# A change to a kernel

A Trainium2 kernel in Tile for eight cores. Each change is traced through the code before it is run; then its result is given, and at the end why.

## The inputs

From the reference program:

~~~python
kernel_name = 'mk_flamingo_gated_d1_seqx_r8_fe298c'
~~~

The reference program's inputs, by name, type and shape, before any split over the cores:

~~~text
x: bfloat16 [32, 56, 256]
ctx_2048: bfloat16 [32, 1500, 256]
g_xattn: bfloat16 [1]
g_ffn: bfloat16 [1]
L0_xattn_Wq: bfloat16 [256, 256]
L0_xattn_Wk: bfloat16 [256, 256]
L0_xattn_Wv: bfloat16 [256, 256]
L0_ffn_W_gate: bfloat16 [16, 256]
L0_ffn_W_qkv: bfloat16 [768, 256]
~~~

## The kernel

This version passes the check below.

~~~python
import concourse.bass as bass
import concourse.tile as tile
from concourse import mybir
BF = mybir.dt.bfloat16
F32 = mybir.dt.float32
U32 = mybir.dt.uint32
ACTF = mybir.ActivationFunctionType
ALU = mybir.AluOpType
AX = mybir.AxisListType
ENG = mybir.EngineType
NB = 4
NT = 56
D = 256
CT = 125
NCH = 12
NC = NB * NCH
GROUPS = [(4 * i, 4) for i in range(12)]
NG = len(GROUPS)
LOC = {}
for _g, (_a, _n) in enumerate(GROUPS):
    for _k in range(_n):
        LOC[_a + _k] = (_g, _k)
SC8 = 8 ** -0.5
SUM_LO, SUM_HI = 2.0 ** -60, 2.0 ** 60
GS = 18
def input_shard_spec():
    ax = ("core_a", "core_b", "hbm")
    return {"x": (ax, None, None), "ctx_2048": (ax, None, None)}
def kernel(tc, ins, outs):
    with tc.manual_schedule(engines={ENG.PE, ENG.Activation, ENG.DVE, ENG.Pool}):
        body(tc, ins, outs)
def body(tc, ins, outs):
    nc = tc.nc
    x, ctx = ins["x"], ins["ctx_2048"]
    out = outs[0]
    Wq, Wk, Wv = ins["L0_xattn_Wq"], ins["L0_xattn_Wk"], ins["L0_xattn_Wv"]
    Wg, Wqkv = ins["L0_ffn_W_gate"], ins["L0_ffn_W_qkv"]
    with (
        tc.sbuf_pool(name="const", bufs=1) as cp,
        tc.sbuf_pool(name="work", bufs=2) as wp,
        tc.psum_pool(name="ps_s", bufs=3) as psS,
        tc.psum_pool(name="ps_x", bufs=1) as psX,
        tc.psum_pool(name="ps_y", bufs=1) as psY,
    ):
        nc.scalar.preload_act_table_set("natural_log_exp_and_others")
        ident = cp.tile([128, 128], BF, name="ident")
        nc.gpsimd.memset(ident[:], 1.0)
        nc.gpsimd.affine_select(out=ident[:], in_=ident[:], pattern=[[-1, 128]], compare_op=ALU.is_equal,
                                fill=0.0, base=0, channel_multiplier=1)
        ctT = [cp.tile([128, 2, 512], BF, name=f"ctT{G}") for G in range(NG)]
        xx = cp.tile([128, 2, D], BF, name="xx")
        xt = [xx[:, p] for p in range(2)]
        w_r = cp.tile([128, 2, 2, D], BF, name="w_r")
        wq_n = cp.tile([128, 2, D], BF, name="wq_n")
        wkvT = cp.tile([128, 2, 4, 128], BF, name="wkvT")
        wqT = cp.tile([128, 2, 2, 128], BF, name="wqT")
        w2T = cp.tile([128, 2, 6, 128], BF, name="w2T")
        wgT = cp.tile([128, 2, 16], BF, name="wgT")
        gx = cp.tile([128, 2], BF, name="gx")
        nc.vector.memset(xx[:], 0.0)
        warm = cp.tile([128, 512], BF, name="warm")
        nc.vector.memset(warm[:], 0.0)
        x_v = x[:].rearrange("(p b) n d -> b n p d", b=2)
        ctx_f = ctx[:].rearrange("b n d -> (b n) d")
        c_s = [500 * G // 16 * 16 for G in range(NG)]
        def load_ctx(G):
            nc.sync.dma_start_transpose(out=ctT[G][:], in_=ctx_f[c_s[G]:c_s[G] + 512])
        nc.scalar.dma_start(out=xx[0:NT], in_=x_v[0])
        nc.scalar.dma_start(out=xx[64:64 + NT], in_=x_v[1])
        nc.scalar.dma_start(out=wq_n[:], in_=Wq[:].rearrange("(h i) c -> i h c", i=128))
        load_ctx(0)
        nc.sync.dma_start_transpose(out=w_r[:, 0], in_=Wk[:])
        nc.sync.dma_start_transpose(out=w_r[:, 1], in_=Wv[:])
        nc.gpsimd.dma_start(out=gx[:, 0:1], in_=ins["g_xattn"][:].unsqueeze(0).to_broadcast([128, 1]))
        nc.gpsimd.dma_start(out=gx[:, 1:2], in_=ins["g_ffn"][:].unsqueeze(0).to_broadcast([128, 1]))
        for G in range(1, NG):
            load_ctx(G)
        nc.sync.dma_start_transpose(out=w2T[:].rearrange("p c k n -> p c (k n)"), in_=Wqkv[:])
        nc.sync.dma_start_transpose(out=wgT[:], in_=Wg[:])
        eps6 = cp.tile([128, 1], F32, name="eps6")
        nc.vector.memset(eps6[:], 1e-6)
        eps5 = cp.tile([128, 1], F32, name="eps5")
        nc.vector.memset(eps5[:], 1e-5)
        bm4 = cp.tile([128, 2, 2], BF, name="bm4")
        bm16 = cp.tile([128, 8], BF, name="bm16")
        with nc.allow_low_precision(reason="exact 0/1 masks"):
            nc.vector.tensor_reduce(bm4[:], ident[:].rearrange("p (j g d i) -> p g i j d", j=4, g=2, i=2), AX.XY, ALU.add)
            nc.vector.tensor_reduce(bm16[:], ident[:].rearrange("p (a d) -> p a d", a=8), AX.X, ALU.add)
        kT = [cp.tile([128, 2, n, 128], BF, name=f"kT{g}") for g, (_, n) in enumerate(GROUPS)]
        kv = [cp.tile([CT, n, 32, GS], BF, name=f"kv{g}") for g, (_, n) in enumerate(GROUPS)]
        for g in range(NG):
            nc.vector.memset(kv[g][:, :, 16:32, 16:17], 1.0)
        NP = 5
        P = [cp.tile([128, 32, 64], BF, name=f"P{i}") for i in range(NP)]
        for t in P:
            nc.gpsimd.memset(t[:, :, NT:64], 0.0)
        for g in range(NG):
            nc.gpsimd.memset(kT[g][:, :, :, CT:128], 0.0)
        bm4f = cp.tile([128, 4, NT], BF, name="bm4f")
        nc.gpsimd.tensor_copy(bm4f[:], bm4[:].rearrange("p g i -> p (g i)").unsqueeze(2).to_broadcast([128, 4, NT]))
        bm16f = cp.tile([128, 8, NT], BF, name="bm16f")
        nc.gpsimd.tensor_copy(bm16f[:], bm16[:].unsqueeze(2).to_broadcast([128, 8, NT]))
        qbd = [cp.tile([128, 2, 4, NT], BF, name=f"qbd{b}") for b in range(NB)]
        att = [cp.tile([128, 32, 8], F32, name=f"att{p}") for p in range(2)]
        for p in range(2):
            nc.gpsimd.memset(att[p][:], 0.0)
        acc = [cp.tile([128, 16, 17], F32, name=f"acc{b}") for b in range(NB)]
        def S_(shape, dt, nm):
            return psS.tile(shape, dt, name=nm, tag="s")
        def X(shape, dt, nm):
            return psX.tile(shape, dt, name=nm, tag="x")
        def Y(shape, dt, nm):
            return psY.tile(shape, dt, name=nm, tag="y")
        def warm_up(ps, n):
            for _ in range(n):
                nc.tensor.matmul(ps[:], ident[:], warm[:], start=True, stop=True, skip_group_check=True)
        def heat(ps, n=1):
            for _ in range(n):
                nc.tensor.matmul(ps, warm[:, 0:ps.shape[0]], warm[:], start=True, stop=True, skip_group_check=True)
        wps = Y([128, 512], F32, "warm")
        warm_up(wps, 8)
        def rsqrt_(dst, src, scale, epst, n, tag):
            t = wp.tile([128, n], F32, name="rs" + tag)
            p = src.shape[0]
            nc.scalar.activation(t[0:p], src, ACTF.Ln, bias=epst[0:p], scale=scale)
            nc.scalar.activation(dst, t[0:p], ACTF.Exp, scale=-0.5)
        def qpath(p, alloc, evac):
            st = wp.tile([128, 6], F32, name="stq")
            mv = wp.tile([128, 2], F32, name="mvq")
            nc.vector.bn_stats(st[:], xt[p])
            nc.vector.bn_aggr(mv[:], st[:])
            yield
            rstd = wp.tile([128, 1], F32, name="rstdq")
            rsqrt_(rstd[:], mv[:, 1:2], 1.0, eps5, 1, "lnq")
            if p == 1:
                yield
            h = wp.tile([128, D], BF, name="hq")
            nc.vector.tensor_scalar(h[:], xt[p], mv[:, 0:1], rstd[:], ALU.subtract, ALU.mult)
            yield
            ps = alloc([128, 2, 128], BF, "hT")
            for c in range(2):
                nc.tensor.transpose(ps[:, c, :], h[:, 128 * c:128 * c + 128], ident[:])
            hT = wp.tile([128, 2, 128], BF, name="hTq")
            evac(hT[:], ps[:])
            yield
            ps = alloc([128, 2, 8, 8, 2], F32, "qps")
            for c in range(2):
                nc.tensor.matmul(ps[:], hT[:, c, :], wqT[:, :, c], start=(c == 0), stop=(c == 1))
            q = wp.tile([128, 16, 8, 2], F32, name="q_f", bufs=1)
            sq = wp.tile([128, 16, 8, 2], F32, name="q_sq", bufs=1)
            pq = ps[:].rearrange("p h g d i -> p (h g) d i")
            if p == 0:
                nc.scalar.activation(sq[:], pq, ACTF.Square)
                nc.vector.tensor_copy(q[:], pq)
            else:
                nc.vector.tensor_copy(q[:], pq)
                yield
                nc.vector.tensor_tensor(sq[:], q[:], q[:], ALU.mult)
            ss = wp.tile([128, 16, 2], F32, name="q_ss")
            nc.vector.tensor_reduce(ss[:], sq[:].rearrange("p g d i -> p g i d"), AX.X, ALU.add)
            yield
            r = wp.tile([128, 16, 2], F32, name="q_r")
            rsqrt_(r[:].rearrange("p g i -> p (g i)"), ss[:].rearrange("p g i -> p (g i)"), 0.125, eps6, 32, "q")
            yield
            qh = wp.tile([128, 16, 8, 2], BF, name="q_h")
            (nc.vector if p == 0 else nc.gpsimd).tensor_tensor(
                qh[:], q[:], r[:].unsqueeze(2).to_broadcast([128, 16, 8, 2]), ALU.mult)
            yield
            pt = alloc([128, 2, 128], BF, "qT")
            qf = qh[:].rearrange("p g d i -> p (g d i)")
            for c in range(2):
                nc.tensor.transpose(pt[:, c, :], qf[:, 128 * c:128 * c + 128], ident[:])
            qT = wp.tile([128, 2, 128], BF, name="qT_sb")
            evac(qT[:], pt[:])
            for b2 in range(2):
                b = 2 * p + b2
                for c in range(2):
                    nc.vector.tensor_tensor(
                        qbd[b][:, c], qT[:, c, 64 * b2:64 * b2 + NT].unsqueeze(1).to_broadcast([128, 4, NT]),
                        bm4f[:], ALU.mult)
                if b == 0:
                    yield
            yield
        rss, kns = {}, {}
        def ctk(u, c):
            G, k = LOC[u]
            o = 500 * G - c_s[G] + CT * k
            return ctT[G][:, c, o:o + CT]
        def kv_out(u):
            G, k = LOC[u]
            if G not in rss:
                rss[G] = wp.tile([CT, GROUPS[G][1], 16, 2], F32, name="kss", bufs=3)
            return G, k
        def st_KV(u, alloc=None, mode="pool"):
            G, k = kv_out(u)
            ps = (alloc or X)([128, 32, 16], F32, "kvp")
            for c in range(2):
                nc.tensor.matmul(ps[0:CT], ctk(u, c), wkvT[:, c], start=(c == 0), stop=(c == 1))
            kk = kv[G][:, k, 0:16, 0:16]
            sq = wp.tile([CT, 16, 8, 2], F32, name="ksq", bufs=2)
            if mode == "act":
                nc.scalar.activation(sq[:].rearrange("p g d i -> p g (d i)"), ps[0:CT, 0:16], ACTF.Square)
                nc.vector.tensor_copy(kk, ps[0:CT, 0:16])
                nc.vector.tensor_reduce(rss[G][:, k], sq[:].rearrange("p g d i -> p g i d"), AX.X, ALU.add)
                return lambda: nc.scalar.copy(kv[G][:, k, 16:32, 0:16], ps[0:CT, 16:32])
            if mode.startswith("evac"):
                nc.scalar.copy(kv[G][:, k, :, 0:16], ps[0:CT])
            else:
                nc.vector.tensor_copy(kv[G][:, k, :, 0:16], ps[0:CT])
            if mode == "dve":
                sqb = wp.tile([CT, 16, 8, 2], BF, name="ksqb", bufs=1)
                nc.vector.tensor_tensor(sqb[:].rearrange("p g d i -> p g (d i)"), kk, kk, ALU.mult)
                nc.vector.tensor_reduce(rss[G][:, k], sqb[:].rearrange("p g d i -> p g i d"), AX.X, ALU.add)
                return None
            nc.gpsimd.tensor_tensor(sq[:].rearrange("p g d i -> p g (d i)"), kk, kk, ALU.mult)
            if mode.endswith("last"):
                return lambda: nc.vector.tensor_reduce(rss[G][:, k], sq[:].rearrange("p g d i -> p g i d"),
                                                       AX.X, ALU.add)
            t1 = wp.tile([CT, 16, 4, 2], F32, name="kt1", bufs=2)
            nc.gpsimd.tensor_tensor(t1[:], sq[:, :, 0:4], sq[:, :, 4:8], ALU.add)
            t2 = wp.tile([CT, 16, 2, 2], F32, name="kt2", bufs=2)
            nc.gpsimd.tensor_tensor(t2[:], t1[:, :, 0:2], t1[:, :, 2:4], ALU.add)
            nc.gpsimd.tensor_tensor(rss[G][:, k], t2[:, :, 0], t2[:, :, 1], ALU.add)
        def st_KV2(u):
            G, k = kv_out(u)
            ps = S_([128, 2, 512], F32, "kvp2")
            for e in range(2):
                for c in range(2):
                    nc.tensor.matmul(ps[0:CT, e], ctk(u + e, c), wkvT[:, c], start=(c == 0), stop=(c == 1))
            sq = wp.tile([CT, 2, 16, 8, 2], F32, name="ksq2", bufs=2)
            sqf = sq[:].rearrange("p e g d i -> p e g (d i)")
            pv = ps[0:CT].rearrange("p e (g d) -> p e g d", d=16)
            dst = kv[G][:, k:k + 2, :, 0:16]
            def square():
                nc.scalar.activation(sqf, pv[:, :, 0:16], ACTF.Square)
            def square_pool():
                nc.gpsimd.tensor_tensor(sqf, dst[:, :, 0:16], dst[:, :, 0:16], ALU.mult)
            def red():
                nc.vector.tensor_reduce(
                    rss[G][:, k:k + 2].rearrange("p e g i -> p (e g) i"), sq[:].rearrange("p e g d i -> p (e g) i d"),
                    AX.X, ALU.add)
            def keys(eng):
                eng(dst[:, :, 0:16], pv[:, :, 0:16])
            def vals(eng):
                eng(dst[:, :, 16:32], pv[:, :, 16:32])
            return square, square_pool, red, keys, vals
        rts = {}
        lns = {}
        def st_LN(G):
            n = GROUPS[G][1]
            lns[G] = wp.tile([CT, n * 32], F32, name="rsk")
            nc.scalar.activation(lns[G][:], rss[G][:].rearrange("p k g i -> p (k g i)"), ACTF.Ln, bias=eps6[0:CT],
                                 scale=0.125)
        def st_EX(G):
            rts[G] = wp.tile([CT, GROUPS[G][1], 16, 2], BF, name="kr_r", bufs=3)
            nc.scalar.activation(rts[G][:].rearrange("p k g i -> p (k g i)"), lns[G][:], ACTF.Exp, scale=-0.5)
        def st_LE(G):
            st_LN(G)
            st_EX(G)
        def st_mul(G):
            n = GROUPS[G][1]
            kn = wp.tile([CT, n, 16, 8, 2], BF, name="kn", bufs=2)
            kns[G] = kn
            for k in range(n):
                nc.vector.tensor_tensor(
                    kn[:, k], kv[G][:, k, 0:16, 0:16].rearrange("p g (d i) -> p g d i", i=2),
                    rts[G][:, k].unsqueeze(2).to_broadcast([CT, 16, 8, 2]), ALU.mult)
        def st_kT(G, alloc=None, evac=None):
            c0, n = GROUPS[G]
            ps = (alloc or Y)([128, 2, n, 128], BF, "kTp")
            for k in range(n):
                kf = kns[G][:, k].rearrange("p g d i -> p (g d i)")
                for h in range(2):
                    nc.tensor.transpose(ps[:, h, k, 0:CT], kf[:, 128 * h:128 * h + 128], ident[0:CT, 0:CT])
            (evac or nc.vector.tensor_copy)(kT[G][:, :, :, 0:CT], ps[:, :, :, 0:CT])
        pairs = {}
        def st_S(c):
            b = c // NCH
            pr = [psS.tile([128, 2, 512], F32, name="s", tag="s") for _ in range(2)]
            pairs[c] = pr
            for h in range(2):
                for j in range(4):
                    sl = slice(32 * j, 32 * j + 32)
                    nc.tensor.matmul(pr[j // 2][:, j % 2, 224 * h:224 * h + 224], kT[LOC[c][0]][sl, h, LOC[c][1]],
                                     qbd[b][sl, h].rearrange("p a n -> p (a n)"), start=(h == 0), stop=True,
                                     skip_group_check=True)
        def st_E(c, t):
            Pt = P[c % NP]
            nc.scalar.activation(
                Pt[:, 16 * t:16 * t + 16, 0:NT].rearrange("p (j s) n -> p j s n", j=2),
                pairs[c][t][:, :, 0:448].rearrange("p j (s n) -> p j s n", n=NT), ACTF.Exp, scale=SC8)
        def st_PV(c, n=2, alloc=None):
            b = c // NCH
            ps = (alloc or Y)([128, 16, 17], F32, "pv")
            first = True
            for cc in range(c, c + n):
                Pt = P[cc % NP]
                for j in range(4):
                    for h in range(2):
                        for g2 in range(2):
                            sidx = (j * 2 + h) * 2 + g2
                            gp = 8 * h + 2 * j + g2
                            nc.tensor.matmul(ps[:, gp], Pt[0:CT, 2 * sidx:2 * sidx + 2].rearrange("p a n -> p (a n)"),
                                             kv[LOC[cc][0]][:, LOC[cc][1], 16 + gp, 0:17], start=first,
                                             stop=(cc == c + n - 1),
                                             skip_group_check=True)
                            first = False
            if c % NCH == 0:
                nc.vector.tensor_copy(acc[b][:], ps[:])
            else:
                nc.vector.tensor_tensor(acc[b][:], ps[:], acc[b][:], ALU.add)
        def finish(b, redo=False):
            p, b2 = b // 2, b % 2
            rec = wp.tile([128, 16], F32, name="rec")
            nc.vector.reciprocal(rec[:], acc[b][:, :, 16])
            av = att[p][:].rearrange("p (g two) d -> p g two d", two=2)
            for o in range(2):
                nc.vector.tensor_tensor(
                    av[64 * b2:64 * b2 + NT, :, o, :], acc[b][64 * o:64 * o + NT, :, 8 * o:8 * o + 8],
                    rec[64 * o:64 * o + NT].unsqueeze(2).to_broadcast([NT, 16, 8]), ALU.mult)
        tg = cp.tile([128, 2], F32, name="tg")
        cmask = cp.tile([128, 8, NT], BF, name="cmask")
        iota16 = cp.tile([128, 16], F32, name="iota16")
        nident = cp.tile([128, 128], BF, name="nident")
        ebuf = cp.tile([128, 16, 64], BF, name="ebuf")
        vbd = [cp.tile([128, 2, 16], BF, name=f"vbd{b2}") for b2 in range(2)]
        def gates():
            gs = cp.tile([128, 2], F32, name="gs")
            nc.gpsimd.tensor_scalar(gs[:], gx[:], 0.0, 2.0, ALU.is_ge, ALU.mult)
            nc.gpsimd.tensor_scalar(gs[:], gs[:], -1.0, None, ALU.add)
            ga = cp.tile([128, 2], F32, name="ga")
            nc.gpsimd.tensor_tensor(ga[:], gx[:], gs[:], ALU.mult)
            yield
            ge = cp.tile([128, 2], F32, name="ge")
            nc.scalar.activation(ge[:], ga[:], ACTF.Exp, scale=-2.0)
            yield
            gl = cp.tile([128, 2], F32, name="gl")
            nc.scalar.activation(gl[:], ge[:], ACTF.Ln, bias=1.0)
            yield
            gd = cp.tile([128, 2], F32, name="gd")
            nc.scalar.activation(gd[:], gl[:], ACTF.Exp, scale=-1.0)
            yield
            gn = cp.tile([128, 2], F32, name="gn")
            nc.gpsimd.tensor_scalar(gn[:], ge[:], -1.0, 1.0, ALU.mult, ALU.add)
            nc.gpsimd.tensor_tensor(gn[:], gn[:], gs[:], ALU.mult)
            nc.gpsimd.tensor_tensor(tg[:], gn[:], gd[:], ALU.mult)
            yield
        def ffn_memsets():
            nc.gpsimd.memset(cmask[:], 0.0)
            for b2 in range(2):
                sl = slice(64 * b2, 64 * b2 + 64)
                nc.gpsimd.affine_select(out=cmask[sl], in_=cmask[sl], pattern=[[0, 8], [-1, NT]],
                                        compare_op=ALU.is_ge, fill=-1e30, base=0, channel_multiplier=1)
            nc.gpsimd.iota(iota16[:], pattern=[[1, 16]], base=0, channel_multiplier=0,
                           allow_small_or_imprecise_dtypes=True)
            nc.gpsimd.memset(ebuf[:], 0.0)
            nc.gpsimd.memset(rmask[:], 0.0)
            nc.gpsimd.tensor_scalar(nident[:], ident[:], -1.0, None, ALU.mult)
            for b2 in range(2):
                nc.gpsimd.memset(rmask[64 * b2:64 * b2 + NT], 1.0)
                nc.gpsimd.memset(vbd[b2][:], 0.0)
        def ffn(p, redo=False):
            tail = p == 1 or redo
            x1 = wp.tile([128, D], F32, name="x1")
            nc.vector.scalar_tensor_tensor(x1[:], att[p][:].rearrange("p h d -> p (h d)"), tg[:, 0:1], xt[p],
                                           ALU.mult, ALU.add)
            if not tail:
                yield
            st = wp.tile([128, 6], F32, name="stf")
            mv = wp.tile([128, 2], F32, name="mvf")
            nc.vector.bn_stats(st[:], x1[:])
            nc.vector.bn_aggr(mv[:], st[:])
            if not tail:
                yield
            hb = wp.tile([128, D], BF, name="hf")
            nc.vector.tensor_scalar(hb[:], x1[:], mv[:, 0:1], None, ALU.subtract)
            yield
            rstd = wp.tile([128, 1], F32, name="rstdf")
            r25 = wp.tile([128, 1], F32, name="r25")
            hT = wp.tile([128, 2, 128], BF, name="hTf")
            def scale():
                rsqrt_(rstd[:], mv[:, 1:2], 1.0, eps5, 1, "lnf")
                nc.gpsimd.tensor_scalar(r25[:], rstd[:], 0.25, None, ALU.mult)
            def turn_rows():
                ps = (X if tail else Y)([128, 2, 128], BF, "hT")
                for c in range(2):
                    nc.tensor.transpose(ps[:, c, :], hb[:, 128 * c:128 * c + 128], ident[:])
                nc.vector.tensor_copy(hT[:], ps[:])
            for f in (scale, turn_rows) if tail else (turn_rows, scale):
                f()
                yield
            if tail:
                pg = X([128, 16], F32, "pgate")
                pq = Y([128, 2, 128], F32, "pqT")
                pkv = [S_([128, 16, 16], F32, f"pkv{k}") for k in range(2)]
                pat = S_([128, 2, 512], F32, "pa")
                pas = [pat[:, 0, 0:448], None]
            else:
                pgq = Y([128, 272], F32, "pgq")
                pg, pq = pgq[:, 256:272], pgq[:, 0:256].rearrange("p (h n) -> p h n", h=2)
            def mm_gate():
                for c in range(2):
                    nc.tensor.matmul(pg[:], hT[:, c], wgT[:, c], start=(c == 0), stop=(c == 1), skip_group_check=True)
            def mm_q():
                for h in range(2):
                    for c in range(2):
                        nc.tensor.matmul(pq[:, h], w2T[:, c, h], hT[:, c], start=(c == 0), stop=(c == 1),
                                         skip_group_check=True)
            def mm_kv(k):
                for c in range(2):
                    nc.tensor.matmul(pkv[k][:], hT[:, c], w2T[:, c, 2 + 2 * k:4 + 2 * k],
                                     start=(c == 0), stop=(c == 1), skip_group_check=True)
            def mm_mask(h):
                nc.tensor.matmul(pas[h][:], ident[:], cmask[:], start=True, stop=False, skip_group_check=True)
            mm_gate()
            if tail:
                mm_kv(0)
                mm_q()
                mm_kv(1)
                mm_mask(0)
                heat(pat[:, 1], 3)
            else:
                mm_q()
            mx = wp.tile([128, 8], F32, name="mx")
            nc.vector.max(mx[:], pg[:])
            mi = wp.tile([128, 8], U32, name="mi")
            nc.vector.max_index(mi[:], mx[:], pg[:])
            mif = wp.tile([128, 1], F32, name="mif")
            nc.vector.tensor_copy(mif[:], mi[:, 0:1])
            oh = wp.tile([128, 16], F32, name="oh")
            nc.vector.tensor_scalar(oh[:], iota16[:], mif[:], None, ALU.is_equal)
            nmx = wp.tile([128, 1], F32, name="nmx")
            nc.gpsimd.tensor_scalar(nmx[:], mx[:, 0:1], rstd[:], -1.0, ALU.mult, ALU.mult)
            qTf = wp.tile([128, 2, 128], BF, name="qTf")
            (nc.scalar.copy if tail else nc.vector.tensor_copy)(qTf[:], pq[:])
            if not tail:
                lg = wp.tile([128, 16], F32, name="lg")
                nc.vector.tensor_copy(lg[:], pg[:])
                pg = lg
            tmp = wp.tile([128, 2, 16, 16], F32, name="ktmp", bufs=1)
            sel = wp.tile([128, 2, 16], F32, name="sel")
            eg = wp.tile([128, 16], F32, name="eg")
            se = wp.tile([128, 1], F32, name="se")
            krep = wp.tile([128, 8, 16], BF, name="krep")
            top1 = wp.tile([128, 1], F32, name="top1")
            topr = wp.tile([128, 1], F32, name="topr")
            def gate_exp():
                nc.scalar.activation(eg[:], pg[:], ACTF.Exp, bias=nmx[:], scale=rstd[:], accum_out=se[:])
            def pick(k):
                nc.vector.tensor_tensor(tmp[:, k], pkv[k][:].rearrange("p h d -> p d h"),
                                        oh[:].unsqueeze(1).to_broadcast([128, 16, 16]), ALU.mult)
            def fold(k):
                nc.vector.tensor_reduce(sel[:, k], tmp[:, k], AX.X, ALU.add)
            def keys():
                pick(0)
                fold(0)
                nc.vector.tensor_scalar(krep[:], sel[:, 0:1, :].to_broadcast([128, 8, 16]), rstd[:], None, ALU.mult)
            def values():
                nc.vector.reciprocal(top1[:], se[:])
                nc.gpsimd.tensor_tensor(topr[:], top1[:], rstd[:], ALU.mult)
                for b2 in range(2):
                    sl = slice(64 * b2, 64 * b2 + 64)
                    for o in range(2):
                        nc.gpsimd.tensor_scalar(vbd[b2][64 * o:64 * o + 64, o], sel[sl, 1], topr[sl], None, ALU.mult)
            if tail:
                keys()
                yield
                gate_exp()
                yield
            else:
                yield
                gate_exp()
                yield
                pkv = [Y([128, 16, 16], F32, "pkv0"), None]
                mm_kv(0)
                keys()
                yield
            pkT = Y([128, 128], BF, "pkT")
            nc.tensor.transpose(pkT[:], krep[:].rearrange("p a d -> p (a d)"), ident[:])
            if tail:
                pas[1] = X([128, 448], F32, "pa")
                mm_mask(1)
                heat(pat[:, 1], 1)
                pick(1)
            kTs = wp.tile([128, 128], BF, name="kTs")
            nc.vector.tensor_copy(kTs[:], pkT[:])
            kbd = wp.tile([128, 2, 8, NT], BF, name="kbd", bufs=1)
            for b2 in range(2):
                nc.vector.tensor_tensor(
                    kbd[:, b2], kTs[:, 64 * b2:64 * b2 + NT].unsqueeze(1).to_broadcast([128, 8, NT]),
                    bm16f[:], ALU.mult)
            if not tail:
                yield
                pkv[1] = X([128, 16, 16], F32, "pkv1")
                mm_kv(1)
                pick(1)
            fold(1)
            values()
            yield
            amb = wp.tile([128, 2, 8], BF, name="amb")
            ev = ebuf[:].rearrange("p (j two) k -> p j (two k)", two=2)
            eT = wp.tile([128, 8, 128], BF, name="eT", bufs=1)
            es = wp.tile([128, 16], F32, name="es")
            ry = wp.tile([128, 16], F32, name="ry")
            def scores(h):
                for b2 in range(2):
                    sl = slice(64 * b2, 64 * b2 + 64)
                    nc.tensor.matmul(pas[h][sl], qTf[:, h, sl], kbd[:, b2], start=False, stop=True,
                                     skip_group_check=True)
            def row_max(h):
                with nc.allow_low_precision(reason="the softmax is invariant to its shift"):
                    nc.vector.tensor_reduce(amb[:, h], pas[h][:].rearrange("p (h k) -> p h k", k=NT), AX.X, ALU.max)
            def shift(h):
                nc.tensor.matmul(pas[h][:], nident[:], amb[:, h].unsqueeze(2).to_broadcast([128, 8, NT]), start=False,
                                 stop=True, skip_group_check=True)
            def soft(h):
                nc.scalar.activation(ebuf[:, 8 * h:8 * h + 8, 0:NT], pas[h][:].rearrange("p (h k) -> p h k", k=NT),
                                     ACTF.Exp, scale=r25[:])
            def sums(h):
                nc.vector.tensor_reduce(es[:, 8 * h:8 * h + 8], ebuf[:, 8 * h:8 * h + 8, 0:NT], AX.X, ALU.add)
            def turn(h, bank, eng):
                pe = bank([128, 4, 128], BF, "pe")
                for j in range(4):
                    nc.tensor.transpose(pe[:, j], ev[:, 4 * h + j], ident[:])
                eng(eT[:, 4 * h:4 * h + 4], pe[:])
            if tail:
                scores(0)
                scores(1)
                row_max(0)
                row_max(1)
                shift(0)
                soft(0)
                shift(1)
                soft(1)
                yield
                sums(0)
                turn(0, Y, nc.vector.tensor_copy)
                turn(1, S_, nc.scalar.copy)
                sums(1)
            else:
                pas = [None, None]
                def first(h):
                    pas[h] = X([128, 448], F32, "pa")
                    mm_mask(h)
                    scores(h)
                    row_max(h)
                first(0)
                yield
                shift(0)
                yield
                soft(0)
                yield
                first(1)
                yield
                turn(0, Y, nc.vector.tensor_copy)
                sums(0)
                yield
                shift(1)
                yield
                soft(1)
                yield
                turn(1, Y, nc.vector.tensor_copy)
                sums(1)
            nc.vector.reciprocal(ry[:], es[:])
            yield
            py = (S_ if tail else X)([128, 8, 32], F32, "py")
            for j in range(8):
                for b2 in range(2):
                    sl = slice(64 * b2, 64 * b2 + 64)
                    nc.tensor.matmul(py[sl, j], eT[:, j, sl], vbd[b2][:].rearrange("p o e -> p (o e)"),
                                     start=True, stop=True)
            yn = wp.tile([128, 16, 16], F32, name="yn")
            nc.vector.tensor_tensor(yn[:], py[:].rearrange("p j (o e) -> p (j o) e", o=2),
                                    ry[:].unsqueeze(2).to_broadcast([128, 16, 16]), ALU.mult)
            nc.vector.scalar_tensor_tensor(xos[p][:], yn[:].rearrange("p h d -> p (h d)"), tg[:, 1:2], x1[:],
                                           ALU.mult, ALU.add)
            yield
        oks = [cp.tile([128, 2, 2, 16], BF, name=f"oks{p}") for p in range(2)]
        rmask = cp.tile([128, 1], BF, name="rmask")
        cnt = [cp.tile([1, 1], mybir.dt.int32, name=f"cnt{p}") for p in range(2)]
        def check_rows(b):
            s = acc[b][:, :, 16]
            nc.gpsimd.tensor_scalar(oks[b // 2][:, b % 2, 0], s, SUM_LO, None, ALU.is_ge)
            nc.gpsimd.tensor_scalar(oks[b // 2][:, b % 2, 1], s, SUM_HI, None, ALU.is_le)
        def guard(p, alloc):
            ps = alloc([1, 64], F32, "cnt")
            nc.tensor.matmul(ps[:], rmask[:], oks[p][:].rearrange("p b t g -> p (b t g)"), start=True, stop=True)
            nc.vector.tensor_reduce(cnt[p][:], ps[:], AX.X, ALU.min)
        def safe_attention(p):
            for b in (2 * p, 2 * p + 1):
                for gp in range(16):
                    h, j, g2 = gp // 8, (gp % 8) // 2, gp % 2
                    sl = slice(32 * j, 32 * j + 32)
                    lhs = qbd[b][sl, h, 2 * g2:2 * g2 + 2].rearrange("p a n -> p (a n)")
                    t = [S_([128, 2, 512], F32, "fs") for _ in range(2)]
                    for G in range(3):
                        nc.tensor.matmul(t[G // 2][0:2 * NT, G % 2], lhs,
                                         kT[3 * b + G][sl, h].rearrange("p k m -> p (k m)"), start=True, stop=True)
                    v = [t[i][0:2 * NT].rearrange("p e (k m) -> p e k m", m=128)[:, 0:2 - i, :, 0:CT] for i in range(2)]
                    mx = wp.tile([128, 3], F32, name="fmx")
                    nc.vector.tensor_reduce(mx[0:2 * NT, 0:1], v[0], AX.XYZ, ALU.max)
                    nc.vector.tensor_reduce(mx[0:2 * NT, 1:2], v[1], AX.XYZ, ALU.max)
                    nc.vector.tensor_tensor(mx[0:2 * NT, 2:3], mx[0:2 * NT, 0:1], mx[0:2 * NT, 1:2], ALU.max)
                    nm = wp.tile([128, 1], F32, name="fnm")
                    nc.vector.tensor_scalar(nm[0:2 * NT], mx[0:2 * NT, 2:3], -SC8, None, ALU.mult)
                    pf = wp.tile([128, 3, 4, CT], BF, name="fp", tag="asb", bufs=1)
                    for i in range(2):
                        nc.scalar.activation(pf[0:2 * NT, 2 * i:2 * i + 2 - i], v[i], ACTF.Exp, bias=nm[0:2 * NT],
                                             scale=SC8)
                    pt = P[gp % NP]
                    for i in range(2):
                        tr = (X, Y)[i]([128, 6, 2 * NT], BF, "ft")
                        for k in range(6):
                            kk = 6 * i + k
                            nc.tensor.transpose(tr[0:CT, k], pf[0:2 * NT, kk // 4, kk % 4], ident[0:2 * NT, 0:2 * NT])
                        nc.vector.tensor_copy(pt[0:CT, 12 * i:12 * i + 12, 0:NT],
                                              tr[0:CT].rearrange("p k (o n) -> p (k o) n", n=NT))
                    po = S_([128, 17], F32, "fo")
                    for kk in range(NCH):
                        nc.tensor.matmul(po[:], pt[0:CT, 2 * kk:2 * kk + 2].rearrange("p a n -> p (a n)"),
                                         kv[3 * b + kk // 4][:, kk % 4, 16 + gp, 0:17], start=(kk == 0),
                                         stop=(kk == NCH - 1))
                    nc.vector.tensor_copy(acc[b][:, gp], po[:])
                finish(b, True)
        def redo_if_unsafe(p):
            with tc.If(flags[p] < 2 * NT, preferred_fallthrough_block=None if p == 0 else False):
                safe_attention(p)
                for _ in ffn(p, True):
                    pass
        xos = [cp.tile([128, D], BF, name=f"xos{p}") for p in range(2)]
        every = [cp.tile([128, 8, D], BF, name=f"every{p}") for p in range(2)]
        out_v = out[:].rearrange("(r q b) n f -> q b n r f", q=2, b=2)
        def send(p):
            with tc.collective(replica_groups=[list(range(8))], shared_outs=[every[p][:]], sems=1) as cc:
                (recv,) = cc.sems
                cc.remote_dma_broadcast_einops(every[p][:], xos[p][:], remote_sem=recv, repeat="R p f -> S p R f")
                cc.wait_inc(recv, 16, acquire=[every[p][:]])
            for b2 in range(2):
                (nc.sync, nc.scalar)[b2 * p].dma_start(out=out_v[p, b2], in_=every[p][64 * b2:64 * b2 + NT])
        vcopy, acopy = nc.vector.tensor_copy, nc.scalar.copy
        q0 = qpath(0, lambda s, d, n: (Y if n == "qT" else S_)(s, d, n), acopy)
        q1 = qpath(1, Y, vcopy)
        ga = gates()
        ffn_memsets()
        next(ga)
        next(q0)
        next(q0)
        ps = X([128, 2, 2, 128], BF, "wt")
        for h in range(2):
            for c in range(2):
                nc.tensor.transpose(ps[:, h, c], wq_n[:, h, 128 * c:128 * c + 128], ident[:])
        acopy(wqT[:].rearrange("p h c (g d i) -> p (h c g) d i", d=8, i=2),
              ps[:].rearrange("p h c (g i d) -> p (h c g) d i", i=2, d=8))
        next(q0)
        warm_up(wps, 1)
        for c in range(2):
            for m in range(2):
                wv = w_r[:, m, c].rearrange("p (n two) -> p two n", two=2)
                vcopy(wkvT[:, c, m].rearrange("p (g d i) -> p g d i", d=8, i=2),
                      wv[:, 0].rearrange("p (g i d) -> p g d i", i=2, d=8))
                (vcopy, acopy)[c](wkvT[:, c, 2 + m], wv[:, 1])
        next(q0)
        sq0, _, r0, k0, v0 = st_KV2(0)
        sq0()
        r0()
        next(q0)
        next(q0)
        sq2, _, r2, k2, v2 = st_KV2(2)
        sq2()
        k0(acopy)
        r2()
        k2(vcopy)
        _, sq4, r4, k4, v4 = st_KV2(4)
        st_LE(0)
        next(q0)
        v0(acopy)
        st_mul(0)
        v2(acopy)
        k4(acopy)
        v4(acopy)
        sq4()
        st_kT(0, Y, vcopy)
        r6 = st_KV(6, X, "last")
        f0, f1 = ffn(0), ffn(1)
        pre, mid, post, act, early = {}, {}, {}, {}, {}
        def at(d, t, f, *a):
            d.setdefault(t, []).append((f, a))
        at(mid, 0, st_KV, 7, X)
        for G in range(1, NG):
            A, n = GROUPS[G]
            if G > 1:
                for k in range(n):
                    at(mid, A - 8 + k, st_KV, A + k, Y if A + k == 8 else X)
            at(post, max(A - 4, 1), st_LE, G)
            at(early if G > 1 else post, max(A - 3, 1), st_mul, G)
            at(pre, A - 2, st_kT, G)
        at(post, 6, lambda: next(q0))
        at(pre, 28, guard, 0, Y)
        flags = []
        def load_flag(p):
            flags.append(nc.values_load(cnt[p][0:1, 0:1], min_val=0, max_val=2 * NT))
        at(post, 45, load_flag, 0)
        for t in (9, 10, 11, 13):
            at(act, t, lambda: next(ga))
        for d, t in ((post, 5), (act, 7), (post, 7), (pre, 8), (pre, 12), (post, 14), (act, 16), (post, 16), (pre, 20)):
            at(d, t, lambda: next(q1, None))
        for d, t in ((post, 26), (post, 27), (early, 28), (pre, 28), (act, 30), (pre, 32), (act, 34), (pre, 36),
                     (early, 40), (pre, 40), (early, 42), (post, 42), (act, 43), (early, 44), (pre, 44), (early, 45),
                     (act, 45), (pre, 46), (post, 47)):
            at(d, t, lambda: next(f0))
        due = [r4, r6]
        for c in range(NC):
            st_S(c)
            for f, a in early.get(c, []):
                f(*a)
            for r in due:
                r()
            st_E(c, 0)
            for f, a in post.get(c, []):
                if f is st_LE and c > 1:
                    st_LN(*a)
            for f, a in act.get(c, []):
                f(*a)
            st_E(c, 1)
            for f, a in post.get(c, []):
                if f is st_LE:
                    if c <= 1:
                        st_LN(*a)
                    st_EX(*a)
            reds = []
            for f, a in mid.get(c, []):
                u = a[0]
                r = f(u, a[1], "dve" if u % 4 == 3 or (u % 4 == 0 and 8 < u < 24) else "pool")
                if r:
                    reds.append(r)
            if c % 2 and c > 1:
                st_PV(c - 3, 2 if c < NC - 1 else 3)
                if c % NCH == 1:
                    finish((c - 13) // NCH)
                    check_rows((c - 13) // NCH)
            for f, a in pre.get(c, []):
                f(*a)
            due = reds
            for f, a in post.get(c, []):
                if f is not st_LE:
                    f(*a)
        for _ in f0:
            pass
        st_PV(NC - 1, 1, S_)
        finish(NB - 1)
        check_rows(NB - 1)
        next(f1)
        redo_if_unsafe(0)
        next(f1)
        next(f1)
        send(0)
        guard(1, S_)
        for _ in range(5):
            next(f1)
        load_flag(1)
        for _ in f1:
            pass
        redo_if_unsafe(1)
        send(1)
~~~

## The check

Each version is built for the chip and then run in the instruction-level simulator with its race detector on. The run must end, and the outputs must be finite and agree with the reference within bounds. A version can fail by a data race, a semaphore race, a deadlock, NaN or inf, wrong values, a read of memory that it has not written, or a refusal by the build. The simulator fills memory that was never written with NaN and refuses most reads of bytes that still belong to an earlier tile. Tile gives a tile its slot at its first write; tiles of one tag take their slots in the order in which the code first writes them, while other ready work may be reordered; a deadlock over slots is found when the kernel is built.

## Change 1, to the kernel above

~~~diff
--- before.py
+++ after.py
@@ -292,6 +292,10 @@
         def st_PV(c, n=2, alloc=None):
             b = c // NCH
             ps = (alloc or Y)([128, 16, 17], F32, "pv")
+            if alloc is None:
+                pf = ps[:].rearrange("p g d -> p (g d)")
+                for _ in range(2 if c < 36 else 6):
+                    nc.tensor.matmul(pf, ident[:], warm[:, 0:272], start=True, stop=True, skip_group_check=True)
             first = True
             for cc in range(c, c + n):
                 Pt = P[cc % NP]
@@ -541,6 +545,9 @@
                 pas = [None, None]
                 def first(h):
                     pas[h] = X([128, 448], F32, "pa")
+                    for _ in range(2):
+                        nc.tensor.matmul(pas[h][:], ident[:], warm[:, 0:448], start=True, stop=True,
+                                         skip_group_check=True)
                     mm_mask(h)
                     scores(h)
                     row_max(h)
@@ -733,6 +740,8 @@
                 r = f(u, a[1], "dve" if u % 4 == 3 or (u % 4 == 0 and 8 < u < 24) else "pool")
                 if r:
                     reds.append(r)
+            if c in (40, 41):
+                heat(X([128, 512], F32, "hot")[:], 2)
             if c % 2 and c > 1:
                 st_PV(c - 3, 2 if c < NC - 1 else 3)
                 if c % NCH == 1:
~~~

### Trace

1. The hunks, in order.
 - `st_PV`: when `alloc is None`, 2 or 6 matmuls of `ident` by `warm[:, 0:272]` go into the fresh Y tile `ps` (tag "y", one slot), ahead of the PV matmuls.
 - `first(h)` in `ffn`, non-tail branch: 2 matmuls of `ident` by `warm[:, 0:448]` go into the X tile `pas[h]` (tag "x", one slot), ahead of `mm_mask(h)`.
 - Main loop, c = 40 and 41: a new X tile "hot" [128, 512] F32 takes 2 heat matmuls, placed after `mid` and before `st_PV` and `pre`.

2. Operands of the `st_PV` matmuls. `ps` is [128, 16, 17] F32, so `p (g d)` is 272 contiguous columns, 1088 bytes, inside one 2 KiB bank. The stationary `ident` is 128 x 128 BF and the moving slice 128 x 272 BF; shapes agree. `warm` is zeroed by `nc.vector.memset(warm[:], 0.0)` and `ident` is built at the top, both before use. The data written is finite zero.

3. Do the bits left by the zero matmuls spoil the PV sums? They set the bits of columns 0..271 on all 128 partitions. The first PV matmul has `start=first`, true, with a stationary of `2*sidx:2*sidx+2` by 64, so M = 128. The Trainium skill's PSUM page says such a matmul clears the bits of the whole bank across the quadrants it writes: here four. The later 15 column groups of chunk one then overwrite, and chunk two adds. Even an add would meet a zero left by the warm matmuls. The sums are unchanged.

4. Does the earlier first write of Y alter the slot order? Trips: c = 3 calls `st_PV(0, 2)` with 2 extra; c = 39 calls `st_PV(36, 2)` with 6; c = 47 calls `st_PV(44, 3)` with 6. The final `st_PV(NC - 1, 1, S_)` passes `alloc` and gets none. The extras stand directly before the matmul that used to write first, on the same PE stream, so the slot wait moves by a few PE instructions with nothing between. The previous Y tile's readers are all earlier in program order. No new cycle arises.

5. `first(h)`: 448 F32 columns are 1792 bytes. After the extras, `mm_mask` has `start=True` over all of `pas[h][:]`, M = 128, so it clears and overwrites. `scores` and `shift` then accumulate as before. The fallback calls `ffn(p, True)`, which is the tail branch, so this code stays out of it.

6. Does "hot" request the single X slot while `f0` holds an X tile whose last reader comes later? That would hang PE, whose order is held by `manual_schedule`. The 19 `next(f0)` are counted.
 - 1 to 5, through act 30: x1, statistics, hb, turn_rows, scale.
 - 6, pre 32: `pgq`, in Y.
 - 7, act 34: `gate_exp`.
 - 8, pre 36: `pkv0`, in Y, and `keys`.
 - 9, early 40: `pkT`, in Y, ending at the non-tail yield after `kbd`.
 - 10, pre 40: `pkv[1] = X(...)`, `mm_kv(1)`, `pick(1)`, `fold(1)`, `values`.
 - 11, early 42: `first(0)`, in X; 12, post 42: shift; 13, act 43: soft.
 - 14, early 44: `first(1)`; 19, post 47: `py`, in X.

7. At c = 40, the previous X user is `st_KV(47)`: A = 44, k = 3 gives step 39. Mode is "dve" (47 % 4 = 3), and its PSUM reader `tensor_copy` is issued in the call. Hot then takes the slot; it has no reader, so it is released after its matmuls, and `pkv1` follows in pre 40. At c = 41, hot needs `pkv1` released; its only reader is `pick(1)`, a DVE instruction already issued in pre 40, waiting only on `mm_kv(1)` and `oh`, both earlier. `first(0)` follows at early 42. The question closes: both placements fall in gaps between X lifetimes.

8. Legality of hot: `heat` uses `warm[:, 0:128]` and 512 columns, 2048 bytes, exactly one bank. X keeps its one slot of one bank, so PSUM totals stay 6 + 1 + 1 = 8 banks. The row-tiled `st_S` matmuls nearby write S banks, so row tiles do not share a bank with these full-array writes.

9. Weighing: the riskiest new access is hot at c = 41, closed by `pick(1)` in pre 40 being the sole reader of `pkv1`. The zero prefill is closed by `start=first` and by `mm_mask`'s `start=True`. No fault was found, so the forecast is a pass.

Verdict before the run: it passes the check (chance of passing: 95 in 100).

### Result

The version passed the check.

## Why change 1 passed

A near version deadlocked:

~~~text
concourse.bass_interp.DeadlockException: Deadlock detected!
Tile hot_2493 (needed by I-2494, InstMatmult from kernel.py::119) is waiting for a slot of tag 'x' of pool 'ps_x' (bufs=1); all of that tag's slots are held by pa_2484.
If the tiles on a line above must be live at the same time, raise bufs= for their tag or give some of them another tag.
Core 0, ins I-2495, InstMatmult from kernel.py::119 deadlocked waiting for instruction I-2494, InstMatmult from kernel.py::119 to start in instruction I-2495
Core 0, ins I-2497, InstMatmult from kernel.py::528 deadlocked waiting for instruction I-2495, InstMatmult from kernel.py::119 to start in instruction I-2497
[cut]
~~~

From that version to this one:

~~~diff
--- before.py
+++ after.py
@@ -295,5 +295,5 @@
             if alloc is None:
                 pf = ps[:].rearrange("p g d -> p (g d)")
-                for _ in range(2):
+                for _ in range(2 if c < 36 else 6):
                     nc.tensor.matmul(pf, ident[:], warm[:, 0:272], start=True, stop=True, skip_group_check=True)
             first = True
@@ -741,5 +741,5 @@
                 if r:
                     reds.append(r)
-            if 40 <= c < 45 and c not in (42,):
+            if c in (40, 41):
                 heat(X([128, 512], F32, "hot")[:], 2)
             if c % 2 and c > 1:
~~~

The rule comes from the code and the message. Pool `ps_x` has one slot for tag 'x', and `manual_schedule` lists `ENG.PE`. So a `hot` matmul that waits for a slot also holds the PE work coded after it.

Both `hot` tiles here fall between X lifetimes. At c = 40 the previous X tile is that of `st_KV(47)`, from step 39; `pkv1` comes later, in pre 40. At c = 41 the sole reader of `pkv1`, `pick(1)`, is already issued; `first(0)` comes only at early 42. The line that keeps this is `if c in (40, 41):`.

The near version also placed `hot` at c = 43 and 44. At 43, `soft(0)` in act 43 has already read `pa`. At 44, `first(1)` in early 44 has just written the second `pa`, and its last users, `shift(1)` (early 45) and `soft(1)` (act 45), come later. `shift(1)` is a PE matmul behind `hot`, while `hot` needs the slot that only they free.

The message names `hot_2493` waiting on `pa_2484`. The trip is c = 44: the next PE item listed, I-2497, is on line 528, which by the hunk header `+545` is the transpose in `turn`, and `turn(0)` is called in pre 44; at c = 43 the matmuls of `st_PV` would come next. The change from 2 to 6 zero matmuls touches only tag 'y'.

On a chip. No chip run of this version is shown, and a pass in the simulator leaves that open.

The trace in hindsight. The forecast was right. Steps 6 and 7 decided it: the 19 calls of `next(f0)` recount to the same segments, with `pkv[1]` in pre 40 and `first(0)` in early 42. `st_KV(47)` does fall at 44 - 8 + 3 = 39, and 47 % 4 = 3 selects "dve". The 1088 bytes, 2048 bytes and 6 + 1 + 1 banks also recount.



The pass settles that neither the `hot` tiles nor the zero matmuls close a slot cycle, which is found when the kernel is built, and in the simulator that the sums in step 3 survive. No step rested on left-out lines.

To carry over. When filler matmuls take a fresh tile of a one-slot PSUM tag in a kernel whose engine order is fixed, list that tag's lifetimes by trip and check that no last use of the previous tile is coded after the new tile's first write.
